# A change to a kernel

A Trainium2 kernel in raw Bass. Each change is traced through the code before it is run; then its result is given, and at the end why.

## The inputs

From the reference program:

~~~python
kernel_name = 'mk_gnn_resnorm_d2_gnn_r8_43d098'
~~~

The reference program's inputs, by name, type and shape:

~~~text
x: float32 [6250, 128]
src: int32 [100000]
dst: int32 [100000]
edge_attr_64: float32 [100000, 64]
edge_weight: float32 [100000]
L0_gnn_Wm: float32 [257, 128]
L0_gnn_bm: float32 [128]
L0_gnn_W1: float32 [256, 128]
L0_gnn_b1: float32 [128]
L0_gnn_W2: float32 [128, 128]
L0_gnn_b2: float32 [128]
L1_gnn_node_att_W: float32 [3, 128, 128]
L1_gnn_rel_att_W: float32 [3, 128, 128]
L1_gnn_rel_att_W1: float32 [3, 64, 128]
L1_gnn_rel_att_b1: float32 [3, 128]
L1_gnn_rel_att_W2: float32 [3, 128]
L1_gnn_rel_att_b2: float32 [3]
L1_gnn_node_fc_W: float32 [128, 128]
L1_gnn_node_fc_b: float32 [128]
L1_gnn_edge_fc_W: float32 [64, 64]
L1_gnn_edge_fc_b: float32 [64]
L1_gnn_out_fc_W: float32 [256, 128]
L1_gnn_out_fc_b: float32 [128]
L1_gnn_gate_W: float32 [128, 1]
L1_gnn_gate_b: float32 [1]
~~~

## The kernel

This version passes the check below. Parts that the changes do not touch are left out, as marked.

~~~python
from contextlib import ExitStack
import concourse.bass as bass
from concourse import mybir
F32 = mybir.dt.float32
I32 = mybir.dt.int32
BF16 = mybir.dt.bfloat16
F32R = mybir.dt.float32r
ALU = mybir.AluOpType
ACT = mybir.ActivationFunctionType
X = mybir.AxisListType.X
P = 128
N, E, D, DE, M = 6250, 100000, 128, 64, 3
# ... lines 13 to 17 left out
GJ = 4
NG = 8
# ... lines 20 to 28 left out
ROOT = float(2.0 ** 50)
PAD_DST = 8191
SRC, DST, ST, FIRST, START = 0, P, 2 * P, 3 * P, 3 * P + 1
TW = 3 * P + 8
EP = 784
EC = EP * P
PG = EP // GJ
G4 = GJ * P
EPS = 1e-5
MINIT = -(-(NT - TAIL * GJ) // IJ)
MAXIT = -(-(NT + -(-N // W) - TAIL * GJ) // IJ)
assert MAXIT * IJ + TAIL * GJ <= JP and NBLK == CB * NCH and NT < PAD_DST
GATE_BANKS = (7, 0, 1, 2, 3, 4)
class Count:
    def __init__(self, eng, sem, base=0):
        self.eng, self.sem, self.base, self.n = eng, sem, base, 0
    def add(self, ins):
        self.n += 1
        ins.then_inc(self.sem, 1)
        return self.n
    def wait(self, n=None):
        self.eng.wait_ge(self.sem, self.base + (self.n if n is None else n))
    def link(self, ins):
        self.add(ins)
        self.wait()
class Semaphores:
    def __init__(self, nc):
        self.nc, self.open, self.ended = nc, [], []
    def __call__(self, *names):
        got = [self.nc.alloc_semaphore(n) for n in names]
        self.open += got
        return got
    def kept(self, *names):
        return [self.nc.alloc_semaphore(n) for n in names]
    def clear_ended(self):
        for s in self.ended:
            self.nc.gpsimd.sem_clear(s)
    def phase_over(self):
        for s in self.ended:
            self.nc.release_semaphore(s)
        self.open, self.ended = [], self.open
def tensors(nc, ctx):
    def sb(name, shape, dt=F32):
        return ctx.enter_context(nc.sbuf_tensor(name, shape, dt))
    t = {}
    t["shift_ident"] = sb("shift_ident", [P, 1 + P])
    t["ident"], t["shift"] = t["shift_ident"][:, 1:1 + P], t["shift_ident"][:, 0:P]
    t["pick"] = sb("pick", [P, P + M])
    t["iota_w"] = sb("iota_w", [P, W])
    t["nit"] = sb("nit", [P, 2], I32)
    t["src_col"] = sb("src_col", [P, JP], I32)
    t["rel_col"] = sb("rel_col", [P, JP])
    t["iota_r"] = sb("iota_r", [P, P])
    t["iota_c"] = sb("iota_c", [P, NBLK])
    t["end_idx"] = sb("end_idx", [P, NBLK], I32)
    t["tile_of_job"] = sb("tile_of_job", [P, JC], I32)
    t["hT"] = sb("hT", [P, ACCW])
    t["has_n"] = sb("has_n", [P, NBLK])
    t["gate_n"] = sb("gate_n", [P, NBLK])
    t["acc"] = sb("acc", [P, 5, ACCW])
    t["gate_col"] = sb("gate_col", [P, M, JP])
    late = Carve(t["src_col"][:, :].bitcast(F32))
    t["wout"], t["outb"], t["gb"] = late((1 + M) * P), late(P), late(1)
    t["banks"] = ctx.enter_context(nc.psum_tensor("banks", [P, 8, 512], F32))
    t["psum"] = [t["banks"][:, i, :] for i in range(8)]
# ... lines 94 to 99 stand in the diff
    def __call__(self, cols, dt=F32, parts=P):
        words = cols if dt in (F32, I32) else -(-cols // 2)
        ap = self.region[0:parts, self.at:self.at + words]
        self.at += words
        assert self.at <= self.region.shape[1], self.at
        return ap if dt == F32 else ap.bitcast(dt)
class RunsInput:
    def __init__(self, nc, ctx, new_sems, t):
        (self.edges_loaded, self.weights_loaded, self.x_loaded, self.out_weights_loaded, self.tables_stored) = new_sems.kept(
            "b_edges_loaded", "b_weights_loaded", "b_x_loaded", "b_out_weights_loaded", "b_tables_stored")
        self.gathered = new_sems.kept(*[f"b_gathered{s}" for s in range(RG)])
        self.ca = ca = region(nc, ctx, "b_region", 8190)
        self.cb = cb = Carve(t["acc"][:, 2:5, :].rearrange("p a b -> p (a b)"))
        self.H = cb(HB * ST16 * P).rearrange("p (k f) -> p k f", f=P)
        self.rows = cb(RG * G4).rearrange("p (s j f) -> p s j f", s=RG, j=GJ)
        self.idx, self.wgt, self.rst = ca(EP, I32), ca(EP), ca(EP)
        self.sideI = ca(4, I32)
        self.weT, self.w1, self.be = ca(2 * DE, parts=DE), ca(M * P, parts=DE), ca(1, parts=DE)
        self.b1, self.w2 = ca(M), ca(M)
        self.wwb = ca(P)
        self.wd, self.w1a, self.w1b, self.w2n = ca(P), ca(P), ca(P), ca(P)
        self.bm, self.hb1 = ca(1), ca(1)
        self.b2r = ca(P)
        ow = Carve(t["gate_col"][:, :, :].rearrange("p a b -> p (a b)"))
        self.att, self.rel = ow(M * P), ow(M * P)
        self.o1, self.o2, self.wout = ow(P), ow(P), ow((1 + M) * P)
    def load_edges(self, sp, i):
        by_part = lambda ap, off: ap[off:off + EC].rearrange("(p k) -> p k", p=P)
        for to, src in ((self.idx, by_part(i["src"], 0)), (self.rst.bitcast(I32), by_part(i["dst"], 1)),
                        (self.sideI[:, 0:2], by_part(i["dst"], 0)[:, 0:2]),
                        (self.sideI[:, 2:4], by_part(i["dst"], 1 + EP)[:, 0:2]), (self.wgt, by_part(i["w"], 0))):
            sp.dma_start(to, src).then_inc(self.edges_loaded, 16)
    def load_feature_weights(self, sp, i):
        for to, src in ((self.wwb, i["ww"].partition_broadcast(P)), (self.weT[:, 0:DE], i["weT"]),
                        (self.weT[:, DE:2 * DE], i["weT"]),
                        (self.w1.rearrange("d (m f) -> d m f", m=M), i["w1"].rearrange("m d f -> d m f")),
                        (self.be, i["be"]), (self.hb1, i["b1"]), (self.b1, i["b1T"]), (self.w2, i["w2T"])):
            sp.dma_start(to, src).then_inc(self.weights_loaded, 16)
    def load_out_weights(self, sp, i):
        for to, src in ((self.att.rearrange("p (m f) -> p m f", m=M), i["attT"].rearrange("m j d -> j m d")),
                        (self.rel.rearrange("p (m f) -> p m f", m=M), i["relT"].rearrange("m j d -> j m d")),
                        (self.o1, i["outW"][0:D, :]), (self.o2, i["outW"][D:2 * D, :])):
            sp.dma_start(to, src).then_inc(self.out_weights_loaded, 16)
    def load_node_weights(self, sp, i):
        for to, src in ((self.wd, i["Wm"][0:D, :]), (self.w1a, i["W1"][0:D, :]), (self.w1b, i["W1"][D:2 * D, :]),
                        (self.w2n, i["W2"]), (self.bm, i["bm"]), (self.b2r, i["b2v"].partition_broadcast(P))):
            sp.dma_start(to, src).then_inc(self.x_loaded, 16)
    def gather(self, pool, d, g, j):
        s, k = g % RG, g * GJ + j
        pool.indirect_dma_start(self.rows[:, s, j, :], None, d["B"],
                                bass.IndirectOffsetOnAxis(self.idx[:, k:k + 1], 0)).then_inc(self.gathered[s], 16)
def phase_tables(nc, new_sems, t, i, d, runs):
    with ExitStack() as ctx:
        (ld, ldw, cst, ch, stt, peS, peR, peT, cpT, pb, bcp) = new_sems("a_loaded", "a_ws_loaded", "a_consts", "a_chain", "a_tiles_stored",
            "a_prefix_done", "a_rows_done", "a_transposed", "a_transposed_copied", "a_b_product", "a_b_copied")
        jr, = new_sems.kept("a_jobs_gathered")
        flat = runs.tables_stored
        ldx = new_sems(*[f"a_x_loaded{c}" for c in range(NCH)])
        bst = new_sems("a_b_even_stored", "a_b_odd_stored")
        accf = t["acc"][:, :, :].rearrange("p a b -> p (a b)")
        ca = cb = Carve(accf)
        v3 = lambda ap, a: ap.rearrange("p (a b) -> p a b", a=a)
        dI = v3(ca(TC * P, I32), TC)
        prevI = v3(ca(TC * P, I32), TC)
        srcI = v3(ca(TC * P, I32), TC)
# ... lines 165 to 182 left out
        bank = t["psum"]
        ident, ones = t["ident"], ca(P)
        block = ctx.enter_context(nc.Block())
        @block.gpsimd
        def _(pool):
# ... lines 188 to 192 left out
            c.add(nc.gpsimd.affine_select(out=ident[:, :], in_=ident[:, :], compare_op=ALU.not_equal, fill=1.0,
                                          base=0, pattern=[[-1, P]], channel_multiplier=1))
            c.add(nc.gpsimd.affine_select(out=upper, in_=ones, compare_op=ALU.is_gt, fill=0.0,
# ... lines 196 to 307 left out
        def _(pe):
# ... lines 309 to 324 left out
            for k in range(TC):
                last = nc.tensor.matmul(bank[2 + k // 4][:, k % 4 * P:k % 4 * P + P],
                                        rec[:, k, START:START + 1].to_broadcast([P, P]), ident[:, :],
# ... lines 328 to 332 left out
            nc.tensor.matmul(bank[0][0:JC, 0:P], base, ident[:, :], start=True, stop=True).then_inc(peT, 1)
            pe.wait_ge(ch, CH_BASE)
            for n, field in enumerate((job[:, :, SRC:SRC + P], rel)):
                for half in range(2):
                    if n:
                        pe.wait_ge(cpT, 2 * n - 1 + half)
                    for k in range(4):
                        last = nc.tensor.matmul(bank[2 + half][:, k * P:(k + 1) * P], field[:, half * 4 + k, :],
                                                ident[:, :], start=True, stop=True)
# ... lines 342 to 347 left out
                    act.wait_ge(bst[c % 2], 16 * (c // 2))
                k = 4 + c % 2 * 2
                nc.scalar.activation(bo[c % 2][:, 0:4 * P], bank[k][:, :], ACT.Copy)
                nc.scalar.activation(bo[c % 2][:, 4 * P:CN], bank[k + 1][:, 0:CN - 4 * P], ACT.Copy).then_inc(bcp, 1)
CH_KM = 12
CH_REC = CH_KM + 3 + 1
CH_TJ = CH_REC + 3 + 2 + JC + 1
CH_BASE = CH_TJ + 8 + 1
def group_bases(nc, ring, eng_type, q, count=GJ):
    at = q % NG * GJ
    _, v = nc.values_load_multi_w_load_instructions(
        ring[0:1, at:at + count], engines=[eng_type], min_val=0, max_val=N,
        skip_runtime_bounds_check_because="the table's entries are held to at most N when it is made")
    return v
def iterations(eng, t):
    return eng.value_load(t["nit"][0:1, 0:1], min_val=MINIT, max_val=MAXIT)
def iterations_but_one(eng, t):
    return eng.value_load(t["nit"][0:1, 1:2], min_val=MINIT - 1, max_val=MAXIT - 1)
def gather_rows(nc, pool, t, table, idx, rows, idx_ready, rows_used, rows_turned, weights_turned, gathered, after_first,
                products_done, scored, spread):
    rest = iterations_but_one(pool, t)
    def gathers(q, part=range(GJ)):
        hold(pool)
        for j in part:
            s = q * GJ + j
            pool.indirect_dma_start(rows[:, s, :], None, table,
                                    bass.IndirectOffsetOnAxis(idx[:, s:s + 1], 0)).then_inc(gathered[q], 16)
    pool.wait_ge(idx_ready, NG)
    for q in range(NG):
        if q in PRODUCTS_BY:
            pool.wait_ge(products_done, PRODUCTS_BY[q])
        if q in TURNED_BY:
            pool.wait_ge(rows_turned, TURNED_BY[q] + NG)
        gathers(q)
        if q == 0:
            after_first()
    with pool.Fori(0, rest) as it:
        for q in range(NG):
            pool.wait_ge(rows_turned, it * NG + (NG + q - LAG + 1 + NG))
            pool.wait_ge(idx_ready, it * NG + (NG + q + 1))
            pool.wait_ge(rows_used, it * NG + (NG + q + 1))
            gathers(q, range(0, GJ // 2))
            pool.wait_ge(weights_turned, it * NG + (NG + q - LAGW + 1 + NG))
            gathers(q, range(GJ // 2, GJ))
    for q in range(TAIL):
        pool.wait_ge(idx_ready, rest * NG + (NG + q + 1))
        pool.wait_ge(rows_used, rest * NG + (NG + q + 1))
        gathers(q)
RG = 6
LAG = 3
PRODUCTS_BY = {2: 4, 3: 8, 4: 13}
TURNED_BY = {5: 1, 6: 2, 7: 3}
LAGW = 6
ST16 = 16
LASTST = 4
AHEAD = 3
HB = 3
LEASH = 4
LOOKS_FROM = 12
NE = 8
NEC = -(-PG // NE)
UNITS = PG // 2
UC = NE // 2
assert PG == 2 * UNITS and NE == 2 * UC
MARK_AT, SEL_AT, COUNT_AT, STEP = 2, 0, 7, 2
# ... lines 413 to 418 stand in the diff
def phase_runs(nc, new_sems, t, i, d, runs):
    with ExitStack() as ctx:
        (pre, pre2, ch, ex, flg, hse, tm, ra, dt, gc, ohd, sel, cnt, has, fxi, fxd, enT, enc, enb,
         hr, hrc, gd, h1, h1c, h2, h2d, xbd, owp, owc, ows) = new_sems(*["b_" + n for n in (
                "fold_product", "fold_copied", "chain", "extra_chain", "flag_rows",
                "setup_done", "mlp_product", "relu_done", "dots_done", "gates_copied", "owner_marked",
                "owner_rows", "owner_counted", "counts_shifted", "fix_index", "fix_done",
                "end_turned", "end_scanned", "end_turned_back", "has_rows", "has_copied", "part_done", "hidden",
                "hidden_copied", "hidden_out", "hidden_out_taken", "x_biased", "out_product", "out_copied",
                "out_stored")])
        fg, fsc = new_sems.kept("b_fix_gathered", "b_fix_stored")
        ld, wld, xl, owl, gat = (runs.edges_loaded, runs.weights_loaded, runs.x_loaded, runs.out_weights_loaded, runs.gathered)
        hst = new_sems(*[f"b_runs_stored{s}" for s in range(HB)])
        eld = new_sems("b_even_features_loaded", "b_odd_features_loaded")
        gst = new_sems(*[f"b_gates_stored{s}" for s in range(2)])
        ca, cb, rows, H = runs.ca, runs.cb, runs.rows, runs.H
        other = Carve(t["gate_col"][:, :, :].rearrange("p a b -> p (a b)"))
        rt = [[c(2 * G4) for _ in range(M)] for c in (cb, other)]
        wgt, rst, dF = runs.wgt, runs.rst, ca(EP + 1)
        dI = rst.bitcast(I32)
        ea = cb(2 * UC * G4).rearrange("p (s e) -> p s e", s=2 * UC)
        gout = [cb(G4) for _ in range(2)]
        wf, w2m = ca(M * P), ca(M * W)
        weT, w1, be, b1, w2, wwb, sideI = runs.weT, runs.w1, runs.be, runs.b1, runs.w2, runs.wwb, runs.sideI
        bf = ca(M)
        side = ca(4)
        mine = ca(NBLK), ca(NBLK)
        later = ca(P)
        oh = [ca(P) for _ in range(2)]
        scr = ca(EP)
        cp = ca(2 * NBLK).rearrange("p (a b) -> p a b", a=2)
        cross, pen, single, fix = ca(1), ca(1), ca(1), ca(1)
        fixI = ca(1, I32)
        penrow, crossrow = ca(P), ca(P)
        total, prev = ca(NBLK), ca(NBLK)
        ctot, inn, fixrows, fixed = ca(P), ca(P), ca(P), ca(P)
        wd, w1a, w1b, w2n, bm, hb1, b2r = runs.wd, runs.w1a, runs.w1b, runs.w2n, runs.bm, runs.hb1, runs.b2r
        nhb1 = ca(1)
        hrep, G = cb(G4), cb(G4)
        att, rel, o1, o2, wout = runs.att, runs.rel, runs.o1, runs.o2, runs.wout
        xT = t["hT"]
        negH1 = t["acc"][:, 0, :]
        xb = t["acc"][:, 1, 0:NP].rearrange("p (b f) -> p b f", f=P)
        bank, banks = t["psum"], t["banks"]
        ident = t["ident"]
        two = lambda k, a, z: banks[:, k:k + 2, a:z]
        halves = lambda ap: ap.rearrange("p (h e) -> p h e", h=2)
        block = ctx.enter_context(nc.Block())
        LASTR = 2 * EP
        def all_stored(s):
            n = len(range(s, EP // ST16, HB))
            return 16 * (n + LASTST - 1 if (EP // ST16 - 1) % HB == s else n)
        def r_done(k):
            return 2 * k + 3 if k < EP - 1 else LASTR
        @block.gpsimd
        def _(pool):
            for g in range(AHEAD, PG):
                if g >= RG:
                    pool.wait_ge(ch, r_done(4 * (g - RG) + 3))
                u = g // 2
                for j in range(GJ):
                    if u > LEASH and (g % 2, j) == (0, 0):
                        pool.wait_ge(dt, u - 3 if u >= LOOKS_FROM else u - LEASH)
                    if u >= LOOKS_FROM and (g % 2, j) == (0, 2):
                        pool.wait_ge(tm, M * u - 5)
                    if u >= LOOKS_FROM and (g % 2, j) == (1, 1):
                        pool.wait_ge(tm, M * u - 3)
                    if u >= LOOKS_FROM and (g % 2, j) == (1, 3):
                        pool.wait_ge(dt, u - 2)
                    runs.gather(pool, d, g, j)
            new_sems.clear_ended()
            pool.wait_ge(fxi, 1)
            for s in range(HB):
                pool.wait_ge(hst[s], all_stored(s))
            pool.indirect_dma_start(fixrows, None, d["runs"],
                                    bass.IndirectOffsetOnAxis(fixI[:, 0:1], 0)).then_inc(fg, 16)
            pool.wait_ge(fxd, 1)
            pool.indirect_dma_start(d["runs"], bass.IndirectOffsetOnAxis(fixI[:, 0:1], 0), fixed, None
                                    ).then_inc(fsc, 16)
            pool.wait_ge(fsc, 16)
        @block.sync
        def _(sp):
            sp.wait_ge(owc, 1)
            sp.dma_start(d["wout"], wout).then_inc(ows, 16)
            for b in range(EP // ST16):
                s = b % HB
                steps = ST16 if b < EP // ST16 - 1 else ST16 // LASTST
                for a in range(0, ST16, steps):
                    sp.wait_ge(ch, r_done(ST16 * b + a + steps - 1))
                    sp.dma_start(d["runs"][0:EC, :].rearrange("(p k) f -> p k f", p=P)
                                 [:, ST16 * b + a:ST16 * b + a + steps, :],
                                 H[:, s * ST16 + a:s * ST16 + a + steps, :]).then_inc(hst[s], 16)
                if b == 1:
                    sp.wait_ge(runs.tables_stored, (1 + 1 + 1 + GJ + 1) * 16)
                    sp.dma_start(xb.rearrange("p b f -> p (b f)"), i["xrow"]).then_inc(xl, 16)
            for s in range(HB):
                sp.wait_ge(hst[s], all_stored(s))
            sp.wait_ge(xl, 7 * 16)
        @block.tensor
        def _(pe):
            pe.wait_ge(wld, 8 * 16)
            nc.tensor.matmul(bank[0][:, 0:M * P], weT, w1, start=True, stop=True)
            for m in range(M):
                last = nc.tensor.matmul(bank[1][:, m:m + 1], w1[:, m * P:(m + 1) * P], be, start=True, stop=True)
            last.then_inc(pre, 1)
            pe.wait_ge(flg, 1)
            nc.tensor.matmul(bank[2][:, 0:P], cross.to_broadcast([P, P]), ident[:, :], start=True, stop=True)
            nc.tensor.matmul(bank[2][:, P:2 * P], pen.to_broadcast([P, P]), ident[:, :], start=True, stop=True
                             ).then_inc(pre, 1)
            pe.wait_ge(owl, 4 * 16)
            for k in range(M):
                nc.tensor.matmul(bank[3][:, 0:P], att[:, k * P:(k + 1) * P], o1, start=(k == 0), stop=(k == M - 1))
            for m in range(M):
                last = nc.tensor.matmul(bank[3][:, (1 + m) * P:(2 + m) * P], rel[:, m * P:(m + 1) * P], o2,
                                        start=True, stop=True)
# ... lines 534 to 543 stand in the diff
                        last = nc.tensor.matmul(bank[4 + n % 2 * 2 + h][:, :],
                                                wf[h * DE:(h + 1) * DE, m * P:(m + 1) * P],
# ... lines 546 to 551 stand in the diff
                for m in range(M):
                    for h in range(2):
                        last = nc.tensor.matmul(bank[3][h * W:(h + 1) * W, :], w2m[:, m * W:(m + 1) * W],
                                                rt[u % 2][m][:, h * G4:(h + 1) * G4], start=(m == 0), stop=(m == M - 1))
                last.then_inc(dt, 1)
            def owner_rows(b):
                pe.wait_ge(ohd, b + 1)
                if b:
                    pe.wait_ge(cnt, b)
                nc.tensor.matmul(bank[1][:, 0:EP // 2], oh[b % 2], dF[:, 0:EP // 2], start=True, stop=True)
                nc.tensor.matmul(bank[2][:, 0:EP // 2 + 1], oh[b % 2], dF[:, EP // 2:EP + 1], start=True, stop=True
                                 ).then_inc(sel, 1)
            def hidden_out(c):
                z, n = widths(c)
                pe.wait_ge(h1c, c + 1)
                for k in range(z):
                    last = nc.tensor.matmul(bank[0][:, k * P:(k + 1) * P], negH1[:, c * G4 + k * P:c * G4 + (k + 1) * P],
                                            w2n, start=True, stop=True)
                last.then_inc(h2, 1)
            def shifted_counts():
                pe.wait_ge(cnt, NBLK)
                view = bank[0][:, 0:2 * NBLK].rearrange("p (a b) -> p a b", a=2)
                nc.tensor.matmul(view, t["shift"], cp, start=True, stop=True)
                nc.tensor.matmul(bank[0][0:1, 2 * NBLK:4 * NBLK], ident[:, P - 1:P], cp, start=True, stop=True
                                 ).then_inc(has, 1)
            def node_part(c):
                z, n = widths(c)
                if c == 0:
                    pe.wait_ge(xl, 7 * 16)
                    pe.wait_ge(has, 2)
                else:
                    pe.wait_ge(h2d, c)
                    pe.wait_ge(gd, c)
                for k in range(z):
                    nc.tensor.matmul(bank[0][:, k * P:(k + 1) * P],
                                     t["has_n"][:, 4 * c + k:4 * c + k + 1].to_broadcast([P, P]), ident[:, :],
                                     start=True, stop=True)
                nc.tensor.matmul(bank[1][:, 0:n], wd, xT[:, c * G4:c * G4 + n], start=True, stop=True).then_inc(hr, 1)
            def hidden_part(c):
                z, n = widths(c)
                pe.wait_ge(gd, c + 1)
                if c:
                    pe.wait_ge(h1c, c)
                nc.tensor.matmul(bank[2][:, 0:n], w1a, xT[:, c * G4:c * G4 + n], start=True, stop=False)
# ... lines 596 to 601 stand in the diff
                    dots(g // 2)
                b, off = divmod(g - SEL_AT, STEP)
                if 0 <= b < NBLK and off == 0:
                    owner_rows(b)
                if g == SHIFT_AT:
                    shifted_counts()
                c, off = divmod(g - PART_PE, PART_STEP)
                if 0 <= c < NC4 and off == 0:
                    node_part(c)
                if 0 <= c < NC4 and off == 2:
                    hidden_part(c)
                if 0 <= c < NC4 and off == 4:
                    hidden_out(c)
            pe.wait_ge(ch, LASTR)
            nc.tensor.transpose(bank[0][:, 0:P], H[:, (EP - 1) % (HB * ST16), :], ident[:, :]).then_inc(enT, 1)
            pe.wait_ge(enc, 1)
            nc.tensor.transpose(bank[1][:, 0:P], inn, ident[:, :]).then_inc(enb, 1)
        @block.scalar
        def _(act):
            def load(k):
                s = k % 2
                act.dma_start(ea[:, s * UC:(s + 1) * UC, :].rearrange("p s e -> p (s e)"), i["ea8"][k, :, :]
                              ).then_inc(eld[s], 16)
            load(0)
            load(1)
            act.wait_ge(pre2, 1)
            def relus(u):
                for m in range(M):
                    n = M * u + m
                    act.wait_ge(tm, n + 1)
                    if m == 0 and u >= 2:
                        act.wait_ge(dt, u - 1)
                    nc.scalar.activation(rt[u % 2][m].rearrange("p (h e) -> p h e", h=2),
                                         two(4 + n % 2 * 2, 0, G4), ACT.Relu, bias=bf[:, m:m + 1]).then_inc(ra, 1)
            def store(u):
                act.wait_ge(gc, u + 1)
                to = d["gates"][2 * u * GJ:2 * (u + 1) * GJ, :].rearrange("(h t) (m e) -> h m t e", h=2, m=M)
                for h in range(2):
                    act.dma_start(to[h], gout[u % 2][h * W:h * W + M, :].rearrange("m (t e) -> m t e", t=GJ)
                                  ).then_inc(gst[u % 2], 16)
            act.wait_ge(owp, 1)
            nc.scalar.activation(wout, bank[3][:, :], ACT.Copy, scale=1.0 / 3.0).then_inc(owc, 1)
            relus(0)
            act.wait_ge(ows, 16)
            for g in range(PG):
                u = g // 2
                if g % 2 == 0:
                    if u + 1 < UNITS:
                        relus(u + 1)
                    act.wait_ge(dt, u + 1)
                    if u >= 2:
                        act.wait_ge(gst[u % 2], 32 * (u // 2))
                    nc.scalar.activation(gout[u % 2][0:2 * W, :], bank[3][0:2 * W, :], ACT.Copy).then_inc(gc, 1)
                    k, at = divmod(u + 1, UC)
                    if at == UC - 1 and k + 2 < NEC:
                        load(k + 2)
                    if u:
                        store(u - 1)
                c, off = divmod(g - PART_PE, PART_STEP)
                if 0 <= c < NC4 and off == 0:
                    z, n = widths(c)
                    act.wait_ge(hr, c + 1)
                    if c:
                        act.wait_ge(gd, c)
                    nc.scalar.activation(hrep[:, 0:n], bank[0][:, 0:n], ACT.Copy).then_inc(hrc, 1)
# ... lines 667 to 675 left out
        def _(dve):
# ... lines 677 to 709 left out
            def extra(g):
# ... lines 711 to 718 left out
                k, off = divmod(g - PART_DVE, PART_STEP)
# ... lines 720 to 778 left out
            def less_hidden(k):
# ... lines 780 to 783 left out
                nc.vector.tensor_tensor(v, v, blocks_view(bank[0], 0, z), ALU.subtract).then_inc(h2d, 1)
# ... lines 785 to 802 left out
def phase_nodes0(nc, new_sems, t, i, d):
    with ExitStack() as ctx:
# ... lines 805 to 829 left out
        bank, banks = t["psum"], t["banks"]
        OUT = [bank[3], bank[7]]
        H = banks[:, 5:7, 0:2 * (P + 1)].rearrange("p a (b f) -> p a b f", f=P + 1)
        ident = t["ident"]
# ... lines 834 to 870 left out
        def _(pe):
            pe.wait_ge(wld, 5 * 16)
            def turn_rows(c):
# ... lines 874 to 877 left out
                for k in range(z):
                    last = nc.tensor.transpose(bank[c % 2][:, k * P:(k + 1) * P], ends[:, 4 * c + k, :], ident[:, :])
# ... lines 880 to 895 left out
            def turn_x1(c):
# ... lines 897 to 900 left out
                for k in range(z):
                    last = nc.tensor.transpose(bank[4][:, k * P:(k + 1) * P], x1[c % 2][:, k, :], ident[:, :])
# ... lines 903 to 912 left out
            def turn_gates(*which):
                for s, b in enumerate(GATE_BANKS):
                    if b in which:
                        for k in range(4):
                            nc.tensor.transpose(bank[b][:, k * P:(k + 1) * P], jg[:, s % 2 * 4 + k, s // 2, :], ident[:, :])
# ... lines 918 to 970 left out
        def _(dve):
# ... lines 972 to 1004 left out
            def copy_h_rows(c):
# ... lines 1006 to 1009 left out
                to = hrow[c % 2].rearrange("p (a b f) -> p a b f", a=2, f=P)
                gate = t["gate_n"][:, 4 * c:4 * c + z]
                if z == 4:
                    nc.vector.tensor_copy(gate.rearrange("p (a b) -> p a b", a=2), H[:, :, :, P])
                    last = nc.vector.tensor_tensor(to, H[:, :, :, 0:P],
                                                   fcbr.unsqueeze(1).unsqueeze(1).to_broadcast([P, 2, 2, P]), ALU.add)
                else:
                    nc.vector.tensor_copy(gate, H[:, 0, 0:z, P])
                    last = nc.vector.tensor_tensor(to[:, 0, 0:z, :], H[:, 0, 0:z, 0:P],
# ... lines 1019 to 1033 left out
def phase_edges(nc, new_sems, t, i, d):
    with ExitStack() as ctx:
        (zero, idxr, tp, hc, wn, sT, pn, mn, sl, lkp, vv, rf, ex, fa, pt, wt, bw, ohs, res, pwl, owl, rpd, hcp, hcc, gsd, ug, ad, sc, ch) = new_sems(
# ... lines 1037 to 1065 left out
        bank, banks = t["psum"], t["banks"]
        TURNED, SCORES, WEIGHTS, BOUNDS = bank[0], bank[1], bank[2], bank[3]
        ident, pick = t["ident"], t["pick"]
# ... lines 1069 to 1074 left out
        CREDIT = NG
        LEAD = 4
        half = NG // 2
        assert TAIL == half
        def over_groups(eng, body):
            for q in range(-LEAD, 0):
                body(0, q, NG)
            last = iterations_but_one(eng, t)
            with eng.Fori(0, last) as it:
                for q in range(NG):
                    body(it, q, NG + NG)
            for q in range(NG + TAIL):
                body(last, q, NG + TAIL)
        def lap(q):
            return q // NG + 1
        @block.gpsimd
        def _(pool):
            def credit():
                for n, (s, per) in enumerate([(hc, 1), (tp, 1), (wn, 1), (sT, 1), (pn, 1), (mn, 1), (sl, 1), (vv, 1),
                                              (rf, 1), (ex, 1), (fa, 1), (pt, 1), (wt, 1), (bw, 1), (ug, 1), (ad, GJ)]):
                    nc.gpsimd.memset(start[:, n:n + 1], 0.0).then_inc(s, per * CREDIT)
            gather_rows(nc, pool, t, d["h"], idx, rows, idxr, ug, tp, pt, gat, credit, hcp, sT, vv)
            new_sems.clear_ended()
        @block.sync
        def _(sp):
            sp.dma_start(gb2, i["b2"].partition_broadcast(P)).then_inc(pwl, 16)
            sp.dma_start(fc, i["fc"]).then_inc(pwl, 16)
            sp.dma_start(fcb, i["fcb"]).then_inc(pwl, 16)
            sp.dma_start(links[:, 0:2 * JP], d["link"].partition_broadcast(P)).then_inc(lk, 16)
            nit = iterations(sp, t)
            def load_rel(it, h):
                sp.wait_ge(rf, it * NG + (half * (h + 1) - NG + CREDIT))
                hold(sp)
                sp.dma_start(relr[:, half * h:half * (h + 1), :].rearrange("p s e -> p (s e)"),
                             d["rel"][:, bass.ds(it * (NG * P) + half * h * P, half * P)].unsqueeze(1)
                             .to_broadcast([GJ, W, half * P])).then_inc(rl[h], 16)
            def load_bases(it, k):
                sp.wait_ge(ad, it * (NG * GJ) + (2 * (k + 1) - NG + CREDIT) * GJ)
                hold(sp)
                sp.dma_start(bases[0:1, 2 * k * GJ:2 * (k + 1) * GJ],
                             d["base"].rearrange("(a n) -> a n", a=1)[:, bass.ds(it * IJ + 2 * k * GJ, 2 * GJ)]
                             ).then_inc(bl[k], 16)
            with sp.Fori(0, nit) as it:
                for h in range(2):
                    load_rel(it, h)
                    load_bases(it, 2 * h)
                    load_bases(it, 2 * h + 1)
            load_rel(nit, 0)
            load_bases(nit, 0)
            load_bases(nit, 1)
            sp.wait_ge(rl[0], nit * 16 + 16)
            sp.wait_ge(rl[1], nit * 16)
            for k in range(NG // 2):
                sp.wait_ge(bl[k], nit * 16 + (16 if k < TAIL // 2 else 0))
            sp.wait_ge(idxr, nit * NG + TAIL)
            hold(sp)
            sp.dma_start(t["wout"], d["wout"]).then_inc(owl, 16)
            sp.dma_start(t["outb"], i["outb"].partition_broadcast(P)).then_inc(owl, 16)
            sp.dma_start(t["gb"], i["gb"].partition_broadcast(P)).then_inc(owl, 16)
            sp.wait_ge(owl, 3 * 16)
        @block.tensor
        def _(pe):
            pe.wait_ge(pwl, 3 * 16)
            for c in range(NC4):
                z, n = widths(c)
                if c >= 2:
                    pe.wait_ge(hcc, c - 1)
                nc.tensor.matmul(bank[5 + c % 2][:, 0:n], fc, t["hT"][:, c * G4:c * G4 + n], start=True, stop=True
                                 ).then_inc(hcp, 1)
            pe.wait_ge(hcc, NC4)
            pe.wait_ge(gsd, 2 * M)
            def turn_rows(it, q):
                s = q % NG
                pe.wait_ge(gat[s], it * 64 + 64 * lap(q))
                pe.wait_ge(hc, it * NG + (q - 1 + 1 + CREDIT))
                for j in range(GJ):
                    last = nc.tensor.transpose(TURNED[:, j * P:(j + 1) * P], rows[:, s * GJ + j, :], ident[:, :])
                last.then_inc(tp, 1)
            def scores(it, q):
                pe.wait_ge(hc, it * NG + (q + 1 + CREDIT))
                pe.wait_ge(wn, it * NG + (q + 1 + CREDIT))
                pe.wait_ge(mn, it * NG + (q - 1 + 1 + CREDIT))
                for j in range(GJ):
                    last = nc.tensor.matmul(SCORES[j * W:(j + 1) * W, 0:P], win[q % 2][:, j * W:(j + 1) * W],
                                            hs[q % 2][:, j * P:(j + 1) * P], start=True, stop=True)
                last.then_inc(sT, 1)
            def spread(it, q):
                pe.wait_ge(mn, it * NG + (q + 1 + CREDIT))
                pe.wait_ge(sl, it * NG + (q + 1 + CREDIT))
                pe.wait_ge(rf, it * NG + (q - 1 + 1 + CREDIT))
                nc.tensor.matmul(BOUNDS[:, 0:8], vals[q % 2][:, 8:9].to_broadcast([P, P]), sel[q % 2][:, 0:8],
                                 start=True, stop=True).then_inc(vv, 1)
            def turn_weights(it, q):
                pe.wait_ge(ex, it * NG + (q + 1 + CREDIT))
                pe.wait_ge(wt, it * NG + (q - 1 + 1 + CREDIT))
                nc.tensor.transpose(WEIGHTS[:, 0:P], PT[q % 2], ident[:, :]).then_inc(pt, 1)
            def sums(it, q):
                s = q % NG
                pe.wait_ge(wt, it * NG + (q + 1 + CREDIT))
                pe.wait_ge(bw, it * NG + (q + 1 + CREDIT))
                pe.wait_ge(ad, it * (NG * GJ) + (q - 2 + 1 + CREDIT) * GJ)
                for j in range(GJ):
                    nc.tensor.matmul(U[q % 2][:, :, j, :], rows[:, s * GJ + j, :], wts[q % 2][:, j, :, :],
                                     start=True, stop=True)
                for k in range(1 + M):
# ... lines 1180 to 1195 stand in the diff
        def _(act):
            act.wait_ge(pwl, 3 * 16)
            for s, b in enumerate(GATE_BANKS):
                m, half = s // 2, s % 2
                nc.scalar.activation(t["gate_col"][:, m, half * 512:half * 512 + 512], bank[b][:, :], ACT.Sigmoid,
                                     bias=gb2[:, m:m + 1]).then_inc(gsd, 1)
            for c in range(NC4):
                z, n = widths(c)
                act.wait_ge(hcp, c + 1)
                nc.scalar.activation(t["hT"][:, c * G4:c * G4 + n], bank[5 + c % 2][:, 0:n], ACT.Identity, bias=fcb
                                     ).then_inc(hcc, 1)
            act.wait_ge(gsd, 2 * M)
            act.wait_ge(hcc, NC4)
            nc.scalar.activation(t["gate_col"][:, :, :], t["gate_col"][:, :, :], ACT.Exp).then_inc(gsd, 1)
            act.wait_ge(lk, 16)
            act.wait_ge(zero, 2)
            def copy_rows(it, q):
                act.wait_ge(tp, it * NG + (q + 1 + CREDIT))
                act.wait_ge(sT, it * NG + (q - 2 + 1 + CREDIT))
                nc.scalar.activation(hs[q % 2], TURNED, ACT.Copy, scale=-1.0).then_inc(hc, 1)
            def windows(it, q):
                act.wait_ge(bl[q % NG // 2], it * 16 + 16 * lap(q))
                hold(act)
                base = group_bases(nc, bases, mybir.EngineType.Activation, q)
                act.wait_ge(sT, it * NG + (q - 2 + 1 + CREDIT))
                hold(act)
                for j in range(GJ):
                    last = nc.scalar.activation(win[q % 2][:, j * W:(j + 1) * W], t["hT"][:, bass.ds(base[j], W)],
                                                ACT.Copy)
                last.then_inc(wn, 1)
            def link_values(it, q):
                act.wait_ge(rf, it * NG + (q - 2 + 1 + CREDIT))
                act.wait_ge(fa, it * NG + (q - 2 + 1 + CREDIT))
                nc.scalar.activation(lnk[q % 2], links[:, bass.ds(it * (NG * 8) + q * 8, 9)], ACT.Copy
                                     ).then_inc(lkp, 1)
            def rescale(it, q):
                act.wait_ge(bl[q % NG // 2], it * 16 + 16 * lap(q))
                hold(act)
                base = group_bases(nc, bases, mybir.EngineType.Activation, q, 1)
                act.wait_ge(fa, it * NG + (q + 1 + CREDIT))
                act.wait_ge(ad, it * (NG * GJ) + (q + CREDIT) * GJ)
                w = acc[0:1, 4, bass.ds(base[0], 1)]
                nc.scalar.activation(w, w, ACT.Copy, scale=fac[q % 4][0:1, :]).then_inc(res, 1)
                w = acc[:, 0, bass.ds(base[0], 1)]
                nc.scalar.activation(w, w, ACT.Copy, scale=fac[q % 4]).then_inc(res, 1)
            def penalty(it, q):
                s = q % NG
                act.wait_ge(rl[s // (NG // 2)], it * 16 + 16 * lap(q))
                act.wait_ge(mn, it * NG + (q - 2 + 1 + CREDIT))
                nc.scalar.activation(pen[q % 2], relr[:, s, :], ACT.Square, bias=wneg, scale=ROOT).then_inc(pn, 1)
            def copy_weights(it, q):
                act.wait_ge(pt, it * NG + (q + 1 + CREDIT))
                act.wait_ge(ug, it * NG + (q - 2 + 1 + CREDIT))
                nc.scalar.activation(wts[q % 2][:, :, 0, :], WEIGHTS[:, 0:P].rearrange("p (j w) -> p j w", j=GJ),
                                     ACT.Copy).then_inc(wt, 1)
            def weigh(it, q):
                act.wait_ge(rf, it * NG + (q + 1 + CREDIT))
                act.wait_ge(pt, it * NG + (q - 2 + 1 + CREDIT))
                nc.scalar.activation(PT[q % 2], low[q % 2], ACT.Exp, bias=ref[q % 2], scale=-1.0).then_inc(ex, 1)
                act.wait_ge(lkp, it * NG + (q + 1))
                nc.scalar.activation(rp[q % 2], lnk[q % 2][:, 0:1], ACT.Identity, bias=vals[(q - 1) % 2][:, 7:8]
                                     ).then_inc(rpd, 1)
                act.wait_ge(rpd, it * NG + (q + 1))
                nc.scalar.activation(fac[q % 4], rp[q % 2], ACT.Exp, bias=vals[q % 2][:, 0:1], scale=-1.0
                                     ).then_inc(fa, 1)
# ... lines 1261 to 1275 left out
        def _(dve):
# ... lines 1277 to 1296 left out
            def lowest(it, q):
# ... lines 1298 to 1301 left out
                dve.wait_ge(rf, it * NG + (q - 2 + 1 + CREDIT))
                hold(dve)
                nc.vector.tensor_tensor_reduce(low[q % 2], pen[q % 2], SCORES[:, 0:P], 1.0, BIG * 0.5,
                                               ALU.add, ALU.min, vals[q % 2][:, 8:9]).then_inc(mn, 1)
# ... lines 1306 to 1322 left out
            def references(it, q):
# ... lines 1324 to 1327 left out
                dve.wait_ge(rf, it * NG + (q - 1 + 1 + CREDIT))
                dve.wait_ge(lkp, it * NG + (q + 1))
                cc.add(nc.vector.tensor_scalar(selpen[a], sel[a], -BIG, BIG, ALU.mult, ALU.add))
                cc.link(nc.vector.tensor_tensor_scan(fwd, lnk[a][:, 0:8], BOUNDS[:, 0:8], vals[b][:, 7:8],
# ... lines 1332 to 1335 left out
                nc.vector.tensor_tensor_reduce(selpen[a], vals[a], selpen[a], 1.0, BIG * 0.5, ALU.add, ALU.min,
                                               ref[a]).then_inc(rf, 1)
            two_bases = []
            def add_windows(it, q):
# ... lines 1340 to 1347 left out
                for j in range(GJ):
                    if j:
                        dve.wait_ge(ad, at + j)
                    w = acc[:, :, bass.ds(base[j], W)]
                    nc.vector.tensor_tensor(w, w, UZ[q % 2][:, :, j, :], ALU.add).then_inc(ad, 1)
# ... lines 1353 to 1372 left out
def phase_nodes1(nc, new_sems, t, i, d, out):
    with ExitStack() as ctx:
# ... lines 1375 to 1394 left out
        bank = t["psum"]
        ident = t["ident"]
# ... lines 1397 to 1442 left out
        def _(pe):
# ... lines 1444 to 1455 left out
            def turn_sums(to, a, z):
                for b in range(a, z):
                    last = nc.tensor.transpose(to[:, K * b:K * (b + 1)], acc[0:K, 4, b * P:(b + 1) * P], ident[0:K, 0:K])
# ... lines 1459 to 1519 left out
        def _(dve):
# ... lines 1521 to 1537 left out
            def join(c):
                z, n = widths(c)
                dve.wait_ge(bi, c + 1)
                for k in range(1, K):
                    to, before = sA[c % 2], done if k > 1 else None
                    done = []
                    for b in range(z):
                        if before:
                            h_.wait(before[b])
                        last = nc.vector.scalar_tensor_tensor(to[:, b, :], bank_of(c, b, k), rz[:, 4 * c + b, k:k + 1],
                                                              to[:, b, :], ALU.mult, ALU.add)
# ... lines 1549 to 1633 left out
~~~

## The check

Each version is built for the chip and then run in the instruction-level simulator with its race detector on. The run must end, and the outputs must be finite and agree with the reference within bounds. A version can fail by a data race, a semaphore race, a deadlock, NaN or inf, wrong values, a read of memory that it has not written, or a refusal by the build. The simulator fills memory that was never written with NaN and refuses most reads of bytes that still belong to an earlier tile.

## Change 1, to the kernel above

~~~diff
--- before.py
+++ after.py
@@ -94,6 +94,10 @@
     return t
 def region(nc, ctx, name, words):
     return Carve(ctx.enter_context(nc.sbuf_tensor(name, [P, words], F32))[:, :])
+def idle_products(nc, t, to, n):
+    halves = t["ident"].bitcast(BF16)
+    for _ in range(n):
+        nc.tensor.matmul(to, halves[:, 0:P], halves[:, 0:2 * P], start=True, stop=True)
 class Carve:
     def __init__(self, region):
         self.region, self.at = region, 0
@@ -413,6 +417,8 @@
 SHIFT_AT, HAS_AT = 100, 105
 PART_PE, PART_DVE, PART_STEP = 104, 108, 5
 NC4 = -(-NBLK // 4)
+PARTS_END = PART_DVE + PART_STEP * (NC4 - 1) + 6
+IDLE_RUNS, IDLE_EDGES = 4, 2
 def widths(c):
     z = min(4, NBLK - 4 * c)
     return z, z * P
@@ -534,10 +540,15 @@
             last.then_inc(owp, 1)
             pe.wait_ge(pre2, 1)
             pe.wait_ge(owc, 1)
+            def fill(u):
+                if 2 * u < SHIFT_AT - 2 or 2 * u > PARTS_END + 4:
+                    idle_products(nc, t, bank[0][:, 0:2 * P], IDLE_RUNS)
             def mlp(u):
                 pe.wait_ge(eld[u // UC % 2], 16 * (u // UC // 2 + 1))
                 for m in range(M):
                     n = M * u + m
+                    if m == 2:
+                        fill(u)
                     if n >= 2:
                         pe.wait_ge(ra, n - 1)
                     for h in range(2):
@@ -546,6 +557,7 @@
                                                 ea[h * DE:(h + 1) * DE, u % (2 * UC), :], start=True, stop=True)
                     last.then_inc(tm, 1)
             def dots(u):
+                fill(u)
                 pe.wait_ge(ra, 3 * (u + 1))
                 if u:
                     pe.wait_ge(gc, u)
@@ -596,6 +608,8 @@
                 nc.tensor.matmul(bank[2][:, 0:n], w1b, G[:, 0:n], start=False, stop=True).then_inc(h1, 1)
             mlp(0)
             for g in range(PG):
+                if g == PARTS_END:
+                    pe.wait_ge(h2d, NC4)
                 if g % 2 == 0:
                     if g // 2 + 1 < UNITS:
                         mlp(g // 2 + 1)
@@ -1180,16 +1194,23 @@
                     last = nc.tensor.matmul(Z[q % 2], pick[:, M - k:M - k + P], wts[q % 2][:, :, k, :],
                                             start=(k == 0), stop=(k == M))
                 last.then_inc(ug, 1)
+            def fill():
+                idle_products(nc, t, BOUNDS[:, P:3 * P], IDLE_EDGES)
             def group(it, q, end):
                 if q + 4 < end:
+                    fill()
                     turn_rows(it, q + 4)
                 if 0 <= q + 3 < end:
+                    fill()
                     scores(it, q + 3)
                 if 0 <= q + 2 < end:
+                    fill()
                     spread(it, q + 2)
                 if 0 <= q + 1 < end:
+                    fill()
                     turn_weights(it, q + 1)
                 if q >= 0:
+                    fill()
                     sums(it, q)
             over_groups(pe, group)
         @block.scalar
~~~

### Trace

1. The diff, hunk by hunk.
 - `idle_products`: a new helper. It reads `t["ident"]` as BF16 and writes `n` products into `to`.
 - Constants: `PARTS_END`, `IDLE_RUNS = 4`, `IDLE_EDGES = 2`.
 - `phase_runs`: `fill(u)` writes `bank[0][:, 0:2 * P]`, called in `mlp` at `m == 2` and at the head of `dots`. No semaphore is incremented.
 - `phase_runs` loop: a new PE wait `pe.wait_ge(h2d, NC4)` at `g == PARTS_END`.
 - `phase_edges`: `fill()` writes `BOUNDS[:, P:3 * P]`, which is bank 3, columns 128 to 383, ahead of each of the five steps of `group`.

2. Operands. `ident` is `shift_ident[:, 1:1 + P]`, 128 fp32 words, so its BF16 view has 256 elements per partition. `halves[:, 0:P]` gives a 128-column stationary operand, and `halves[:, 0:2 * P]` gives 256 moving columns, exactly the view. The start is 4 bytes into the row, aligned for BF16. The halves of 1.0 are 0 and 1.0, so products are finite. The output is fp32, 256 columns, 1024 bytes of a 2 KiB bank. Both operands are in SBUF, and `ident` was made in `phase_tables`. Nothing here is unwritten or illegal.

3. Numbers. N = 6250 gives NBLK = 49 and NC4 = 13. PARTS_END = 108 + 5*12 + 6 = 174. PG = 196, UNITS = 98. `2 * u < 98` admits u = 0..48; `2 * u > 178` admits u = 90..97.

4. Does the first fill hit the fold's data in bank 0? `weT` times `w1` goes to `bank[0][:, 0:384]`. The PE waits `pre2` at 1 before `mlp(0)`, and `mlp` reads `wf`, the folded copy, behind that same wait. The copy itself is left out, but `wf` could not be valid without it, so the bank's reader is finished. Closed by `pe.wait_ge(pre2, 1)`.

5. Does an early fill meet the counts? The last early ones are `mlp(48)` at g = 94 and `dots(48)` at g = 96. `mlp(49)` at g = 96 is barred, since 98 is not below 98. `shifted_counts` writes bank 0 at g = 100, later on the same queue. The Trainium skill's TensorE page says that matmuls start and complete in program order, so the counts land last. In between, `owner_rows` uses banks 1 and 2, `dots` bank 3 and `mlp` banks 4 to 7, so bank 0 has no reader there.

6. Do the late fills meet the node parts? `hidden_out(12)` is issued at g = 104 + 60 + 4 = 168, and DVE's read in `less_hidden` ends with `.then_inc(h2d, 1)`. The wait for 13 stands at g = 174; the first late fill is in `mlp(90)` at g = 178. The final transpose into bank 0 follows on the same queue. Ordered on every schedule.

7. Can that new wait stop the kernel? At g = 174 the PE has issued `dots(86)`, so `dt` reaches 87, and `mlp(87)`, so `tm` reaches 264. Pool needs `dt` at u - 2 and `tm` at 3u - 3 for the second group of a unit: u = 89 needs 87 and 264. Gathers through group 179 are therefore free to go. DVE's part 12 begins at g = 168 with a step of 5, so its rows do not hang on the waiting PE. The exact trip of `less_hidden(12)` is in lines left out; the printed offsets put it well inside 179. No cycle appears.

8. Do the fills break an accumulation group? `dots` runs its fill before its first `start=True`, and the pair for `w1a` and `w1b` in bank 2 has no fill between. A `start=True` clears bits only in its own bank, here bank 0. In the edge phase, `Z`'s accumulation inside `sums` has the fill ahead of it. Nothing is broken.

9. Edge phase, first trip. `group(it, -4, end)` runs a fill into bank 3 before `turn_rows(0)`. Bank 3 still held gates read by `act` in the Sigmoid loop; `pe.wait_ge(gsd, 2 * M)` stands at 6 and all six reads have finished. Closed.

10. Edge phase, a middle trip, q = 8. The PE runs `fill`, `turn_rows(12)`, `fill`, `scores(11)`, `fill`, `spread(10)`, `fill`, `turn_weights(9)`, `fill`, `sums(8)`. `spread(10)` writes `BOUNDS[:, 0:8]` and increments `vv`. DVE's `references(10)` takes `BOUNDS[:, 0:8]` as an input of `tensor_tensor_scan`, and later increments `rf`.
 The next PE instructions after `spread(10)` are the two products of `fill()` into bank 3. The waits on `ex` and `wt` stand inside `turn_weights`, after that fill. So does anything hold the fill until the scan has read bank 3?

11. Test. The line that keeps bank 3 apart from its reader is in `spread`: `pe.wait_ge(rf, it * NG + (q - 1 + 1 + CREDIT))`. It guards `spread(10)`'s own product and what the PE issues after it, but only against the scans up to `references(9)`. The fill before `spread(10)` is also ahead of that line, so it need not wait for `references(9)` either. The fill before `sums(8)` follows a wait for `ex` of 9, which says that `references(9)` is over but nothing of `references(10)`. No wait orders these products with the scan of group 10, in the first lap, the loop or the tail.

12. Does the choice of columns save it? The scan reads columns 0 to 7 and the fill writes 128 to 383, so no byte is shared and `start=True` clears bits, not data: the values would stay right. But the Trainium skill's PSUM page states that a TensorE write and a VectorE read in the same bank and quadrant at once collide even at disjoint columns, and that software must guard by bank and quadrant. Both accesses span all 128 partitions, all four quadrants of bank 3. In `phase_runs` the fills had a bank without a live reader; here the bank has one in every group.

13. Weighing. The bank 0 fills are closed by `pre2`, queue order and `h2d`; the operands are sound; no hang is seen. What remains is the fill in `BOUNDS` right after `spread`, unordered with DVE's read of the same bank in every group. A detector that goes by bank reports it as a race; one that goes only by bytes would let it through with right values. The forecast is a PSUM bank conflict between PE and DVE in `phase_edges`.

Verdict before the run: it fails with a data race (chance of passing: 40 in 100).

### Result

The version failed with a data race.

~~~text
PsumBankConflict: PSUM bank conflict (core 0): DVE READ(banks) and the earlier PE WRITE(banks) both use PSUM bank 3, partitions 0-31, and nothing orders them: the earlier instruction is PE instruction #2252 and engine DVE is only synchronized with PE instructions through #2238.
Prior Instruction I-12317 :  PE Matmult out=[dt.float32@banks_set+1664:[[4096, 128], [1, 256]]] in=[dt.bfloat16@shift_ident_set+2:[[258, 128], [1, 256]], dt.bfloat16@shift_ident_set+2:[[258, 128], [1, 128]]] start_tensor_calc=True stop_tensor_calc=True tile_size=(128, 128) tile_position=(0, 0) 
Current Instruction I-14958 : DVE TensorScalarPtr out=[dt.float32@d_region_set+9481:[[9588, 128], [1, 8]]] in=[dt.float32@d_region_set+9463:[[9588, 128], [1, 8]], dt.float32@d_region_set+9461:[[9588, 128], [1, 1]], dt.float32@banks_set+1536:[[4096, 128], [1, 8]]] op0=AluOpType.add reverse0=False op1=AluOpType.min reverse1=False apply_transpose=False is_tensor_scalar_addr=False is_scalar_tensor_tensor=True is_tensor_tensor_scan=True negate_second_output=False  update:S[d_scan_chain]++1
~~~

## Trying a fix

Step 11 found it: the prior PE Matmult at `banks` offset 1664 is `fill()` in `BOUNDS` from column 128; the current DVE scan reads offset 1536, column 0, bank 3. Each fill must follow the wait that frees its bank; no bank stays idle, so each step supplies its own.

~~~diff
--- before.py
+++ after.py
@@ -1160,13 +1160,15 @@
             def turn_rows(it, q):
                 s = q % NG
+                pe.wait_ge(hc, it * NG + (q - 1 + 1 + CREDIT))
+                fill(TURNED)
                 pe.wait_ge(gat[s], it * 64 + 64 * lap(q))
-                pe.wait_ge(hc, it * NG + (q - 1 + 1 + CREDIT))
                 for j in range(GJ):
                     last = nc.tensor.transpose(TURNED[:, j * P:(j + 1) * P], rows[:, s * GJ + j, :], ident[:, :])
                 last.then_inc(tp, 1)
             def scores(it, q):
+                pe.wait_ge(mn, it * NG + (q - 1 + 1 + CREDIT))
+                fill(SCORES)
                 pe.wait_ge(hc, it * NG + (q + 1 + CREDIT))
                 pe.wait_ge(wn, it * NG + (q + 1 + CREDIT))
-                pe.wait_ge(mn, it * NG + (q - 1 + 1 + CREDIT))
                 for j in range(GJ):
                     last = nc.tensor.matmul(SCORES[j * W:(j + 1) * W, 0:P], win[q % 2][:, j * W:(j + 1) * W],
@@ -1174,18 +1176,24 @@
                 last.then_inc(sT, 1)
             def spread(it, q):
+                pe.wait_ge(rf, it * NG + (q - 1 + 1 + CREDIT))
+                fill(BOUNDS)
                 pe.wait_ge(mn, it * NG + (q + 1 + CREDIT))
                 pe.wait_ge(sl, it * NG + (q + 1 + CREDIT))
-                pe.wait_ge(rf, it * NG + (q - 1 + 1 + CREDIT))
                 nc.tensor.matmul(BOUNDS[:, 0:8], vals[q % 2][:, 8:9].to_broadcast([P, P]), sel[q % 2][:, 0:8],
                                  start=True, stop=True).then_inc(vv, 1)
             def turn_weights(it, q):
+                pe.wait_ge(wt, it * NG + (q - 1 + 1 + CREDIT))
+                fill(WEIGHTS)
                 pe.wait_ge(ex, it * NG + (q + 1 + CREDIT))
-                pe.wait_ge(wt, it * NG + (q - 1 + 1 + CREDIT))
                 nc.tensor.transpose(WEIGHTS[:, 0:P], PT[q % 2], ident[:, :]).then_inc(pt, 1)
             def sums(it, q):
                 s = q % NG
+                pe.wait_ge(ad, it * (NG * GJ) + (q - 2 + 1 + CREDIT) * GJ)
+                idle = t["ident"].bitcast(BF16)[:, 0:P]
+                for _ in range(2 * IDLE_EDGES):
+                    nc.tensor.matmul(U[q % 2][:, :, 0, :], idle, idle.rearrange("p (k w) -> p k w", w=W),
+                                     start=True, stop=True)
                 pe.wait_ge(wt, it * NG + (q + 1 + CREDIT))
                 pe.wait_ge(bw, it * NG + (q + 1 + CREDIT))
-                pe.wait_ge(ad, it * (NG * GJ) + (q - 2 + 1 + CREDIT) * GJ)
                 for j in range(GJ):
                     nc.tensor.matmul(U[q % 2][:, :, j, :], rows[:, s * GJ + j, :], wts[q % 2][:, j, :, :],
@@ -1195,21 +1203,16 @@
                                             start=(k == 0), stop=(k == M))
                 last.then_inc(ug, 1)
-            def fill():
-                idle_products(nc, t, BOUNDS[:, P:3 * P], IDLE_EDGES)
+            def fill(to):
+                idle_products(nc, t, to[:, P:3 * P], IDLE_EDGES)
             def group(it, q, end):
                 if q + 4 < end:
-                    fill()
                     turn_rows(it, q + 4)
                 if 0 <= q + 3 < end:
-                    fill()
                     scores(it, q + 3)
                 if 0 <= q + 2 < end:
-                    fill()
                     spread(it, q + 2)
                 if 0 <= q + 1 < end:
-                    fill()
                     turn_weights(it, q + 1)
                 if q >= 0:
-                    fill()
                     sums(it, q)
             over_groups(pe, group)
~~~

Each fill now follows the wait that frees its step's bank (`hc`, `mn`, `rf`, `wt`, `ad`) and precedes the remaining waits; the step's own products then overwrite it in queue order. Reordering waits of one step adds no dependency, so no cycle. The risk is a reader in a left-out line that only the later wait covers, most plausibly one of `WEIGHTS`, or the unprinted layout of `U`. Both look unlikely. Chance of passing: 83 in 100.

The patched version passed the check.

The run confirms that the bank 3 conflict is gone and that the five reordered steps neither hang nor race; the patched version was not run on a chip. The patch cures the fault. The forecast's "the step's own products then overwrite it" is false for `SCORES`, `BOUNDS` and `WEIGHTS`: columns 128 to 383 lie outside those products. "no bank stays idle" and `U`'s layout rest on left-out lines. Given up: filling during the wait that frees each bank.

## Why change 1 failed

The rule that decides the case is in the message, as step 12 had it: two engines are kept apart by bank and quadrant. Before the change, `BOUNDS` had one PE write per group, in `spread`, behind the wait for the previous group's `rf`, and it increments `vv` when it is done; DVE's wait for `vv` is taken to stand in the left-out lines of `references`.

On a chip the Trainium skill says that a PE write and a VectorE read of one bank and quadrant at once raise an error and mostly return wrong data; harm needs the two to overlap in time (not run).

The trace in hindsight. Steps 10 to 12 decided it, and they hold, provided the `q = 8` of step 10 is read as a running group number: the loop passes `q` from 0 to 7, and the tail's `q = 8` skips `turn_rows`, since `q + 4 < end` is 12 < 12.

The message settles the doubt in step 13 that a detector by bytes "would let it through": this one goes by bank. Step 4 inferred the fold's copy, and step 7 the trip of `less_hidden(12)`, both of which stand in left-out lines. The run reached the edge phase, so the new `h2d` wait did not hang, and the bank 0 fills, kept in the patched version, raised nothing.

To carry over. When matmuls are added to a PSUM bank in quadrants that another engine reads, check that each one is ordered after the last read there and before the next; unused columns of that bank give no protection.
